# A change to a kernel

A Trainium2 kernel in raw Bass. Each change is traced through the code before it is run; then its result is given, and at the end why.

## The inputs

The reference program's inputs, by name, type and shape:

~~~text
L0_attn_x: float32 [4, 1024, 128]
L0_attn_Wq: float32 [128, 128]
L0_attn_Wk: float32 [128, 128]
L0_attn_Wv: float32 [128, 128]
L0_attn_Wo: float32 [128, 128]
L0_ffn_w_router: float32 [8, 128]
L0_ffn_w_gate: float32 [8, 352, 128]
L0_ffn_w_up: float32 [8, 352, 128]
L0_ffn_w_down: float32 [8, 128, 352]
~~~

## The kernel

This version passes the check below. Parts that the changes do not touch are left out, as marked.

~~~python
from contextlib import ExitStack
import numpy as np
import concourse.bass as bass
from concourse import mybir
ALU = mybir.AluOpType
ACT = mybir.ActivationFunctionType
AX = mybir.AxisListType
F32 = mybir.dt.float32
F32R = mybir.dt.float32r
BF16 = mybir.dt.bfloat16
U32 = mybir.dt.uint32
I32 = mybir.dt.int32
P = 128
B, S, D = 4, 1024, 128
JT = S // P
HJ = JT // 2
NHB = 2 * B
NT = B * JT
H, DH = 16, 8
HG = 4
NG = B * H // HG
GB = H // HG
NPART = 3
SROWS = NPART * NPART * DH
KROWS = P
VA = DH + 1
E, I = 8, 352
ST = 256
SJ = ST // P
TOP = 2
TB = 4
FT = 40
IC = [(0, 128), (128, 128), (256, I - 256)]
WCOL = 2 * I + 3 * P
EPS = 1e-6
LN_EPS = 1e-5
BIG = 3.0e38
QH = 512
QKCLIP = 5.0
SHIFT = (1.0 + 2.0 * (DH - 1) * QKCLIP * QKCLIP) / (2.0 * DH ** 0.5)
NIT = NG // 2
STEPS = 2 * 2 * JT
FFN0 = 2
FK = 8
NFFN = FT // FK
GU = 3 * FK
X_AT = (0, 3, 7, 11, 15, 18, 22, 26)
Y_AT = (5, 8, 12, 16, 20, 23, 27, 31)
GU_AT = {x + 1 + c: 3 * k + c for k, x in enumerate(X_AT) for c in range(3)}
class Stage:
    def __init__(self, lo, hi, qkv=(), wo=(), logits=(), ffn=False, late=None):
        self.lo, self.hi, self.ffn, self.carry, self.last = lo, hi, ffn, lo > 0, hi == NIT
        self.qkv, self.wo, self.late, self.logits = qkv, wo, late, logits
        uses = [(8 * n + 9, "o", n) for n in range(3)]
# ... lines 55 to 72 left out
    def use(self, kind, n=0):
        return self.uses.index((kind, n))
STAGES = [
# ... lines 76 to 81 left out
SPLIT_ACT = {1: "squares", 3: "roots", 5: "first", 7: "second"}
SPLIT_DVE = {2: "sums", 4: "time", 6: "rest", 8: "last"}
HEAD_USES = [("vT", 0)] + [("qkv", j) for j in range(HJ)] + [("part", t) for t in range(NPART)]
RANK_AT = 17
FIRST_TILES_AT = 22
HEAD_HB = 2
TAIL_USES = [("o", 3), ("aT", 0), ("proj", 0)]
K_SINH = 14
OUT_AT = (14, 19, 27)
EPI = ((0, 2 * JT), (2 * JT, 3 * JT), (3 * JT, 3 * JT + HJ), (3 * JT + HJ, NT))
def factorial(n):
    return 1.0 if n < 2 else n * factorial(n - 1)
def block_program(nc, x, wqkv, wo, wr, wpack, out):
# ... lines 95 to 97 left out
    qk_d = nc.dram_tensor("qk_parts", (2, B, GB, NPART, DH * HG, S), BF16, kind="Internal").ap()
    v_d = nc.dram_tensor("v_aug", (B, GB, P, JT, HG * VA), F32, kind="Internal").ap()
    xs_d = nc.dram_tensor("expert_in", (FT * ST, D), F32, kind="Internal").ap()
    ys_d = nc.dram_tensor("expert_out", (FT * ST, D), F32, kind="Internal").ap()
    xs_rows = xs_d.rearrange("(f p j) d -> f p j d", p=P, j=SJ)
    ys_rows = ys_d.rearrange("(f p j) d -> f p j d", p=P, j=SJ)
    with ExitStack() as ctx:
        def sb(name, shape, dt=F32):
            return ctx.enter_context(nc.sbuf_tensor(name, shape, dt))
        def sem(name):
            return ctx.enter_context(nc.semaphore(name))
        ps = ctx.enter_context(nc.psum_tensor("ps", [P, 8, 512], F32))
        x_all = sb("x_all", [P, B, JT, D])
        xn_all = sb("xn_all", [P, B, JT, D])
        v_all = sb("v_all", [P, B, JT, D])
        attn = sb("attn", [P, NIT, 2, JT, HG * DH])
        wproj = sb("wproj", [P, NHB, HJ, D])
        osb = sb("osb", [P, QH])[:]
        th = sb("th", [P, 2, ST])[:]
        ga = sb("ga", [P, 2, ST])[:]
        rows4 = sb("rows4", [P, HJ, D])[:]
        rT = sb("rT", [P, QH])[:]
        xs_hi, xs_lo = (sb(n, [P, ST], F32R)[:] for n in ("xs_hi", "xs_lo"))
        w_hi, w_lo = (sb(n, [P, 2, 2, P], F32R)[:] for n in ("w_hi", "w_lo"))
        stats = sb("stats", [P, JT, 6])
        mv = sb("mv", [P, NT, 2])
        ident = sb("ident", [P, P])
        identb = sb("identb", [P, P], BF16)
        wqkv_s = sb("wqkv_s", [P, 3 * D])
        wo_s = sb("wo_s", [P, D])
        wr_s = sb("wr_s", [P, E])
        col = {n: sb("c_" + n, [P, B, JT]) for n in (
            "sd", "rstd", "ss", "x0", "z", "zp", "m", "r", "a", "ln", "d", "d0", "dd", "q", "dn",
            "dne", "rec", "sc", "v0", "w1", "w2")}
        slot = [sb(f"slot{k}", [P, NT], U32) for k in range(TOP)]
        tile_expert = sb("tile_expert", [1, FT], I32)
        qk = sb("qk", [P, HJ, 2 * D])
        rest = sb("rest", [P, HJ, 2 * D])
        qss = sb("qss", [P, 2 * HJ * GB, HG])
        parts = sb("parts", [P, NPART, HJ, 2 * D], BF16)
        partT = sb("partT", [P, NPART, 2, HJ * P], BF16)
        vbuf = sb("vbuf", [P, GB, HJ, HG * VA])
        qst = [sb(f"qst{k}", [KROWS, HG, S], BF16) for k in range(2)]
        kst = [sb(f"kst{k}", [KROWS, HG, S], BF16) for k in range(2)]
        vst = [sb(f"vst{k}", [P, JT, HG * VA]) for k in range(2)]
        ex = sb("ex", [P, 2, HG, QH])
        orec = sb("orec", [P, HJ, HG])
        w_ex = [sb(f"w_ex{k}", [P, WCOL]) for k in range(TB)]
        xs_s = [sb(f"xs_s{k}", [P, SJ, D]) for k in range(TB)]
        ys_s = [sb(f"ys_s{k}", [P, SJ, D]) for k in range(TB)]
        hT = sb("hT", [P, 2, 3, ST])
        tiny = {n: sb("t_" + n, [P, NT]) for n in ("m1", "m2", "r1", "r2", "dm", "em", "s1")}
        iota_e = sb("iota_e", [P, E])
        iota_n = sb("iota_n", [P, B * S // ST])
        iota_t = sb("iota_t", [1, FT])
        cnt = {n: sb("n_" + n, [P, E]) for n in ("n", "tl", "ct", "off")}
        halves = sb("halves", [P, NT - JT])
        one_eps = sb("one_eps", [P, NT - JT])
        ln_eps = sb("ln_eps", [P, NT - JT])
# ... lines 157 to 166 left out
        rest_r = wproj[:].rearrange("p a j d -> p (a j d)")[0:1, 3328:]
        cmpt = rest_r[:, 0:FT * E].rearrange("p (f e) -> p f e", e=E)
        tef = rest_r[:, FT * E:FT * E + FT]
        def bank(n, dt=F32):
            return ps[:, n, :] if dt == F32 else ps[:, n, :].bitcast(dt)
        O_BANK, GU_BANK, LENT = 4, 5, 7
        names = """consts x_loaded w_loaded zeros_set zero_filled vbuf_ones stacks_zero
            stats_ready mv_ready sd_ready rstd_ready xn_ready clipped vsq_ready ss_ready
            xnT_psum xnT_ready head_logits logits_read
            chain_dve chain_roots ln_ready plus_one router_dve mask_ready rank_psum exp_dm slots_ready experts_ready scattered
            rows_ready lent_written lent_read qksq_ready qkss_ready q0_ready comp0
            p0_ready rest_ready p1_ready p2_ready part_stored v_stored
            scores_ready exp_done pv_done o_free o_rec
            xs_hi_ready w_hi_ready w_split gu_psum tanh_done gate_done h_ready
            norm2_ready norm_ready epi_dve fss_ready x0_ready y_added out_ready out_stored""".split()
        s = {n: sem(n) for n in names}
        stack_loaded = [sem(f"stack_loaded{k}") for k in range(2)]
        tile_loaded = [sem(f"tile_loaded{k}") for k in range(TB)]
        y_stored = [sem(f"y_stored{k}") for k in range(TB)]
        y_back = [sem(f"y_back{b}") for b in range(B)]
        NSTACK = 1 + NPART + 1
        def affine(i, a, c):
            return i * a + c
        def lent_base(sg, it):
            before = HEAD_HB * len(HEAD_USES) + sum(len(t.uses) * (t.hi - t.lo) for t in STAGES if t.hi <= sg.lo)
            return lambda c: affine(it, len(sg.uses), before - sg.lo * len(sg.uses) + c)
        def rows_base(sg, it):
            before = HEAD_HB + sum(t.nfill * (t.hi - t.lo) for t in STAGES if t.hi <= sg.lo)
            return lambda c: affine(it, sg.nfill, before - sg.lo * sg.nfill + c)
        LENT_ALL = HEAD_HB * len(HEAD_USES) + sum(len(t.uses) * (t.hi - t.lo) for t in STAGES)
        ROWS_ALL = HEAD_HB + sum(t.nfill * (t.hi - t.lo) for t in STAGES)
        def run(eng, body):
            for sg in STAGES:
                if sg.hi - sg.lo == 1:
                    body(sg, sg.lo)
                else:
                    with eng.Fori(sg.lo, sg.hi) as it:
                        body(sg, it)
        block = ctx.enter_context(nc.Block())
        @block.sync
        def _(sp):
            for k in range(TB):
                sp.sem_inc(y_stored[k], 16)
            sp.dma_start(x_all[:, 0], x_d[0]).then_inc(s["x_loaded"], 16)
            sp.dma_start(wqkv_s[:], wqkv).then_inc(s["w_loaded"], 16)
            sp.dma_start(wr_s[:], wr).then_inc(s["w_loaded"], 16)
            sp.dma_start(wo_s[:], wo).then_inc(s["w_loaded"], 16)
            for b in range(1, B):
                sp.wait_ge(s["x_loaded"], 16 * b)
                sp.dma_start(x_all[:, b], x_d[b]).then_inc(s["x_loaded"], 16)
            def store_v(b, half):
                sp.dma_start(v_d.rearrange("b g p (a j) n -> b a p g (j n)", a=2)[b, half],
                             vbuf[:].rearrange("p g j n -> p g (j n)")).then_inc(s["v_stored"], 16)
            def store_part(b, half, t):
                dst = qk_d.rearrange("w b g t n (a s) -> w b t a g n s", a=2)
                for w in range(2):
                    sp.dma_start(dst[w, b, t, half], partT[:, t, w, :]).then_inc(s["part_stored"], 16)
# ... lines 224 to 236 left out
            def load_tile(f, k):
                e = sp.value_load(tile_expert[0:1, bass.ds(f, 1)], min_val=0, max_val=E - 1)
                sp.dma_start(w_ex[k][:], wpack[e]).then_inc(tile_loaded[k], 16)
                sp.dma_start(xs_s[k][:], xs_rows[f]).then_inc(tile_loaded[k], 16)
# ... lines 241 to 256 left out
            def iteration(sg, it):
                lent = lent_base(sg, it)
                for st in range(STEPS):
                    if st == 1 and sg.carry:
                        sp.wait_ge(s["pv_done"], it * 4)
                        load_stack(it * 2 + 1, 1)
                    if sg.ffn and st in Y_AT:
                        k = Y_AT.index(st)
                        sp.wait_ge(s["lent_read"], lent(sg.use("y", k) + 1))
                        f = affine(it, FK, k - FFN0 * FK)
                        sp.dma_start(ys_rows[f], ys_s[k % TB][:]).then_inc(y_stored[k % TB], 16)
                        if sg.hi < FFN0 + NFFN or k < FK - TB:
                            load_tile(affine(it, FK, k - FFN0 * FK + TB), k % TB)
                    if sg.hi == FFN0 and st == FIRST_TILES_AT:
                        sp.wait_ge(s["experts_ready"], 1)
                        sp.wait_ge(s["scattered"], 16 * TOP * NT)
                        for k in range(TB):
                            load_tile(k, k)
                    for i, (offset, steps, parts_at) in enumerate(sg.qkv):
                        hb = it + offset
                        if st == steps[-1]:
                            sp.wait_ge(s["lent_read"], lent(sg.use("qkv", (i, HJ - 1)) + 1))
                            store_v(hb // 2, hb % 2)
                        if st in parts_at:
                            t = parts_at.index(st)
                            sp.wait_ge(s["lent_read"], lent(sg.use("part", (i, t)) + 1))
                            store_part(hb // 2, hb % 2, t)
                    if st == sg.late:
                        sp.wait_ge(s["pv_done"], it * 4 + 2)
                        if sg.qkv:
                            sp.wait_ge(s["part_stored"], affine(it, 32 * NPART, 3 * 32 * NPART))
                            sp.wait_ge(s["v_stored"], affine(it, 16, 3 * 16))
                        load_stack(it * 2 + 2, 0)
            run(sp, iteration)
# ... lines 291 to 295 left out
        def _(pool):
# ... lines 297 to 305 left out
            g.memset(ln_eps[:], LN_EPS).then_inc(c, 1)
            pool.wait_ge(c, 8)
            eye = dict(compare_op=ALU.not_equal, fill=1.0, base=0, pattern=[[-1, P]], channel_multiplier=1)
            g.affine_select(out=ident[:], in_=ident[:], **eye).then_inc(c, 1)
# ... lines 310 to 318 left out
            g.memset(vbuf[:], 1.0).then_inc(s["vbuf_ones"], 1)
            pool.wait_ge(s["vbuf_ones"], 1)
            for i, stack in enumerate((kst[0], qst[0], kst[1], qst[1])):
                g.memset(stack[64:KROWS], 0.0).then_inc(s["stacks_zero"], 1)
                pool.wait_ge(s["stacks_zero"], i + 1)
            g.memset(zeros, 0.0).then_inc(s["zeros_set"], 1)
            def root(out, x, done, plus=None, count=None):
                n = int(np.prod(x.shape[1:]))
                if plus is not None:
                    g.tensor_tensor(out, x, plus[:, 0:n], ALU.add).then_inc(s["plus_one"], 1)
                    pool.wait_ge(s["plus_one"], count)
                    x = out
                g.tensor_tensor(out, x, halves[:, 0:n], ALU.pow).then_inc(done, 1)
            def number(n, t0, t1):
                return col[n][:].rearrange("p b j -> p (b j)")[:, t0:t1]
            pool.wait_ge(s["mv_ready"], B)
            root(number("sd", JT, NT), mv[:, JT:NT, 1], s["sd_ready"], ln_eps, 1)
            for b in range(1, B):
                pool.wait_ge(s["clipped"], b + 1)
                pool.wait_ge(s["ss_ready"], b)
                v = v_all[:, b, :, 1:]
                g.tensor_tensor(vsq[:, :, 1:], v, v, ALU.mult).then_inc(s["vsq_ready"], 1)
            pool.wait_ge(s["ss_ready"], B)
            root(number("x0", JT, NT), number("ss", JT, NT), s["chain_roots"], one_eps, 2)
            pool.wait_ge(s["chain_dve"], 13 + 3)
            root(number("r", JT, NT), number("m", JT, NT), s["chain_roots"])
            pool.wait_ge(s["chain_dve"], 13 + 7)
            root(number("dn", JT, NT), number("q", JT, NT), s["chain_roots"])
            pool.wait_ge(s["slots_ready"], TOP)
            pool.wait_ge(s["zero_filled"], 16 * (FT * ST * D // P // 1024))
            rows = xn_all[:].rearrange("p b j d -> p (b j) d")
            for t in range(NT):
                for k in range(TOP):
                    g.indirect_dma_start(xs_d, bass.IndirectOffsetOnAxis(ap=slot[k][:, t:t + 1], axis=0),
                                         rows[:, t, :], None).then_inc(s["scattered"], 16)
            for k in range(TB):
                pool.wait_ge(y_stored[k], 16 + 16 * FT // TB)
            pool.wait_ge(s["scattered"], 16 * TOP * NT)
            for t in range(NT):
                for k, dst in ((0, xn_all), (1, v_all)):
                    g.indirect_dma_start(dst[:].rearrange("p b j d -> p (b j) d")[:, t, :], None, ys_d,
                                         bass.IndirectOffsetOnAxis(ap=slot[k][:, t:t + 1], axis=0)
                                         ).then_inc(y_back[t // JT], 16)
        @block.scalar
        def _(act):
            A = nc.scalar.activation
            def number(n, t0, t1):
                return col[n][:].rearrange("p b j -> p (b j)")[:, t0:t1]
            def deviation(t0, t1):
                act.wait_ge(s["mv_ready"], t1 // JT)
                A(number("sd", t0, t1), mv[:, t0:t1, 1], ACT.Sqrt, bias=LN_EPS).then_inc(s["sd_ready"], 1)
            def log_map(part, group, t0, t1):
                if part == "x0":
                    act.wait_ge(s["ss_ready"], t1 // JT)
                    A(number("x0", t0, t1), number("ss", t0, t1), ACT.Sqrt, bias=1.0 + EPS).then_inc(s["chain_roots"], 1)
                elif part == "roots":
                    act.wait_ge(s["chain_dve"], 13 * group + 3)
                    A(number("r", t0, t1), number("m", t0, t1), ACT.Sqrt).then_inc(s["chain_roots"], 1)
                    act.wait_ge(s["chain_dve"], 13 * group + 7)
                    A(number("dn", t0, t1), number("q", t0, t1), ACT.Sqrt).then_inc(s["chain_roots"], 1)
                else:
                    act.wait_ge(s["chain_dve"], 13 * group + 8)
                    A(number("ln", t0, t1), number("a", t0, t1), ACT.Ln).then_inc(s["ln_ready"], 1)
# ... lines 382 to 386 left out
            def split(part, hb):
                if part == "squares":
                    A(rest[:], qk[:], ACT.Square).then_inc(s["qksq_ready"], 1)
                elif part == "roots":
                    act.wait_ge(s["qkss_ready"], hb + 1)
                    A(qss[:], qss[:], ACT.Sqrt, bias=1.0 + EPS).then_inc(s["q0_ready"], 1)
                elif part == "first":
                    act.wait_ge(s["comp0"], affine(hb, 2, 2))
                    A(parts[:, 0], qk[:], ACT.Copy).then_inc(s["p0_ready"], 1)
                else:
                    act.wait_ge(s["rest_ready"], hb + 1)
                    A(parts[:, 1], rest[:], ACT.Copy).then_inc(s["p1_ready"], 1)
# ... lines 399 to 402 left out
            def iteration(sg, it):
                for st in range(STEPS):
                    for hp in range(2):
                        act.wait_ge(s["scores_ready"], affine(it, 2 * STEPS, 2 * st + hp + 1))
                        A(ex[:, st % 2, 2 * hp:2 * hp + 2, :], ps[:, 2 * hp:2 * hp + 2, :], ACT.Exp,
                          scale=DH ** -0.5, bias=SHIFT).then_inc(s["exp_done"], 1)
                        if hp == 0 and sg.ffn and st - 1 in GU_AT:
                            n = GU_AT[st - 1]
                            m = IC[n % 3][1]
                            act.wait_ge(s["gu_psum"], affine(it, GU, n + 1 - FFN0 * GU))
                            A(th[0:m, n % 2, :], bank(GU_BANK + n % 2)[0:m, 0:ST], ACT.Tanh,
                              scale=0.5).then_inc(s["tanh_done"], 1)
                    for i, (offset, steps, _) in enumerate(sg.qkv):
                        if st == steps[-1] + 1:
                            act.wait_ge(s["lent_read"], lent_base(sg, it)(sg.use("qkv", (i, HJ - 1)) + 1))
                        if st - steps[-1] in SPLIT_ACT:
                            split(SPLIT_ACT[st - steps[-1]], it + offset)
                    if sg.lo == 0:
                        if st == 20:
                            log_map("log", 1, JT, NT)
                        if st == 19:
                            act.wait_ge(s["mask_ready"], 2)
                            A(tiny["em"][:], tiny["dm"][:], ACT.Exp).then_inc(s["exp_dm"], 1)
                    if sg.lo == NIT - 2:
                        if st == 8:
                            norms(0)
                        if st == 19:
                            time_parts(0)
                    if sg.last:
                        if st in (6, 29):
                            norms({6: 1, 29: 2}[st])
                        if st == 12:
                            time_parts(1)
            def norms(group):
                act.wait_ge(s["norm2_ready"], group + 1)
                A(number("sd", *EPI[group]), number("q", *EPI[group]), ACT.Sqrt).then_inc(s["norm_ready"], 1)
            def time_parts(group):
                act.wait_ge(s["fss_ready"], group + 1)
                A(number("x0", *EPI[group]), number("ss", *EPI[group]), ACT.Sqrt, bias=1.0 + EPS
                  ).then_inc(s["x0_ready"], 1)
# ... lines 443 to 447 left out
        def _(dve):
            V = nc.vector
            tiles = lambda v: v.rearrange("p b j d -> p (b j) d")
            number = lambda n: col[n][:].rearrange("p b j -> p (b j)")
            def token_stats(b):
                dve.wait_ge(s["x_loaded"], 16 * (b + 1))
                if b:
                    dve.wait_ge(s["mv_ready"], b)
                for j in range(JT):
                    ins = V.bn_stats(stats[:, j], x_all[:, b, j])
                ins.then_inc(s["stats_ready"], 1)
                dve.wait_ge(s["stats_ready"], b + 1)
                for j in range(JT):
                    ins = V.bn_aggr(mv[:, b * JT + j], stats[:, j])
                ins.then_inc(s["mv_ready"], 1)
            def inverse_deviation(group, t0, t1):
                dve.wait_ge(s["sd_ready"], group + 1)
                V.reciprocal(number("rstd")[:, t0:t1], number("sd")[:, t0:t1]).then_inc(s["rstd_ready"], 1)
                dve.wait_ge(s["rstd_ready"], group + 1)
            def normalise(b):
                for t in range(b * JT, (b + 1) * JT):
                    ins = V.tensor_scalar(tiles(xn_all[:])[:, t], tiles(x_all[:])[:, t], mv[:, t, 0:1],
                                          number("rstd")[:, t:t + 1], ALU.subtract, ALU.mult)
                ins.then_inc(s["xn_ready"], 1)
                dve.wait_ge(s["xn_ready"], b + 1)
                V.tensor_scalar(v_all[:, b], xn_all[:, b], 8.0, -8.0, ALU.min, ALU.max).then_inc(s["clipped"], 1)
            def turn_xn(b):
                if b:
                    dve.wait_ge(s["logits_read"], b)
                for half in range(2):
                    dve.wait_ge(s["xnT_psum"], 2 * b + half + 1)
                    V.tensor_copy(xnT[:, half * QH:(half + 1) * QH], bank(GU_BANK + half)).then_inc(s["xnT_ready"], 1)
            def keep_logits(b, src):
                return V.tensor_copy(rt["logit"][:, b * JT * E:(b + 1) * JT * E], src[:, 0:JT * E]
                                     ).then_inc(s["logits_read"], 1)
            def sum_v(b):
                dve.wait_ge(s["vsq_ready"], b + 1)
                V.tensor_reduce(col["ss"][:, b], vsq[:, :, 1:], AX.X, ALU.add).then_inc(s["ss_ready"], 1)
            done = [0]
            def link(ins):
                done[0] += 1
                ins.then_inc(s["chain_dve"], 1)
                dve.wait_ge(s["chain_dve"], done[0])
            def log_map(part, group, t0, t1):
                C = {n: number(n)[:, t0:t1] for n in col}
# ... lines 493 to 522 left out
            def fill_v(hb):
                t = bass.ds(hb * HJ, HJ)
                V.tensor_tensor(rows4[:, :, 1:], tiles(v_all[:])[:, t, 1:],
                                number("sc")[:, t].unsqueeze(2).to_broadcast((P, HJ, D - 1)), ALU.mult)
                V.tensor_copy(rows4[:, :, 0], number("v0")[:, t]).then_inc(s["rows_ready"], 1)
            def read_qkv(src, j):
                V.tensor_scalar(qk[:, j, :], src[:, 0:2 * D], QKCLIP, -QKCLIP, ALU.min, ALU.max)
                V.tensor_copy(vbuf[:, :, j, :].rearrange("p g (h c) -> p g h c", h=HG)[:, :, :, 0:DH],
                              src[:, 2 * D:3 * D].rearrange("p (g h c) -> p g h c", g=GB, h=HG)
                              ).then_inc(s["lent_read"], 1)
# ... lines 533 to 535 left out
            def split(part, hb):
                if part == "sums":
                    dve.wait_ge(s["qksq_ready"], hb + 1)
                    V.tensor_reduce(qss[:], sums, AX.X, ALU.add).then_inc(s["qkss_ready"], 1)
                elif part == "time":
                    dve.wait_ge(s["q0_ready"], hb + 1)
                    V.tensor_scalar(wgc[:, :, 0, :, 0, :], tq[:, :, 0], -1.0, None, ALU.mult).then_inc(s["comp0"], 1)
                    V.tensor_copy(wgc[:, :, 1, :, 0, :], tq[:, :, 1]).then_inc(s["comp0"], 1)
                elif part == "rest":
                    dve.wait_ge(s["p0_ready"], hb + 1)
                    V.tensor_tensor(rest[:], qk[:], parts[:, 0], ALU.subtract).then_inc(s["rest_ready"], 1)
                else:
                    dve.wait_ge(s["p1_ready"], hb + 1)
                    V.tensor_tensor(parts[:, 2], rest[:], parts[:, 1], ALU.subtract).then_inc(s["p2_ready"], 1)
            def part_copy(src, t):
                V.tensor_copy(partT[:, t].rearrange("p w s -> p (w s)"), src).then_inc(s["lent_read"], 1)
# ... lines 552 to 574 left out
            def R(ins):
                steps[0] += 1
                ins.then_inc(s["router_dve"], 1)
                dve.wait_ge(s["router_dve"], steps[0])
# ... lines 579 to 581 left out
            T = {n: t[:] for n, t in tiny.items()}
            N = {n: t[:] for n, t in cnt.items()}
            def best_expert(best, oh, key, src):
                R(V.tensor_reduce(T[best], te(src), AX.X, ALU.max))
                R(V.tensor_tensor(te("eq"), te(src), by_e(T[best]), ALU.is_equal))
                R(V.tensor_tensor(te("eq"), te("eq"), iota_te, ALU.mult))
                R(V.tensor_reduce(T[key], te("eq"), AX.X, ALU.max))
                R(V.tensor_tensor(te(oh), iota_te, by_e(T[key]), ALU.is_equal))
            def choose_first():
                dve.wait_ge(s["logits_read"], B)
                dve.wait_ge(s["consts"], 14)
                best_expert("m1", "oh1", "r1", "logit")
            def choose_second():
                R(V.scalar_tensor_tensor(out=rt["l2"], in0=rt["oh1"], scalar=-BIG, in1=rt["logit"], op0=ALU.mult,
                                         op1=ALU.add))
                best_expert("m2", "oh2", "r2", "l2")
            def choices():
                V.tensor_tensor(et("mask").rearrange("p e t -> p t e"), te("oh1"), te("oh2"), ALU.add
                                ).then_inc(s["mask_ready"], 1)
                V.tensor_tensor(T["dm"], T["m2"], T["m1"], ALU.subtract).then_inc(s["mask_ready"], 1)
            def counts():
                dve.wait_ge(s["rank_psum"], 1)
                R(V.tensor_copy(rt["tot"], bank(GU_BANK)[:, 0:E * NT]))
                R(V.tensor_tensor_scan(rt["incl"], one8[:], rt["tot"], 0.0, ALU.mult, ALU.add))
                R(V.tensor_tensor(rt["excl"], rt["incl"], rt["tot"], ALU.subtract))
            def expert_offsets():
                R(V.tensor_tensor(N["n"], et("incl")[:, :, NT - 1], et("excl")[:, :, 0], ALU.subtract))
                R(V.tensor_tensor(cmp16, N["n"].unsqueeze(2).to_broadcast((P, E, ni)),
                                  iota_n[:].unsqueeze(1).to_broadcast((P, E, ni)), ALU.is_gt))
                R(V.tensor_reduce(N["tl"], cmp16, AX.X, ALU.add))
                R(V.tensor_tensor_scan(N["ct"], one8[:, 0:E], N["tl"], 0.0, ALU.mult, ALU.add))
                R(V.tensor_tensor(N["off"], N["ct"], N["tl"], ALU.subtract))
                R(V.scalar_tensor_tensor(out=N["off"], in0=N["off"], scalar=float(ST), in1=et("excl")[:, :, 0],
                                         op0=ALU.mult, op1=ALU.subtract))
            def ranks():
                R(V.tensor_tensor(et("excl"), et("excl"), by_t(N["off"]), ALU.add))
                R(V.tensor_tensor(rt["rk"], rt["excl"], bank(GU_BANK)[:, E * NT:2 * E * NT], ALU.add))
            def slots(k, oh):
                R(V.tensor_tensor(te("s1p"), te(oh), et("rk").rearrange("p e t -> p t e"), ALU.mult))
                R(V.tensor_reduce(T["s1"], te("s1p"), AX.X, ALU.add))
                V.tensor_copy(slot[k][:], T["s1"]).then_inc(s["slots_ready"], 1)
                dve.wait_ge(s["slots_ready"], k + 1)
            def tile_experts():
                R(V.tensor_tensor(cmpt, iota_t[:].unsqueeze(2).to_broadcast((1, FT, E)),
                                  N["ct"][0:1].unsqueeze(1).to_broadcast((1, FT, E)), ALU.is_ge))
                R(V.tensor_reduce(tef, cmpt, AX.X, ALU.add))
                V.tensor_scalar(tile_expert[:], tef, float(E - 1), None, ALU.min).then_inc(s["experts_ready"], 1)
            def expert_weights():
                dve.wait_ge(s["exp_dm"], 1)
                R(V.tensor_scalar(T["s1"], T["em"], 1.0, None, ALU.add))
                R(V.reciprocal(number("w1"), T["s1"]))
                R(V.tensor_tensor(number("w2"), T["em"], number("w1"), ALU.mult))
# ... lines 634 to 666 left out
            def L(ins):
                links[0] += 1
                ins.then_inc(s["epi_dve"], 1)
                dve.wait_ge(s["epi_dve"], links[0])
            def sum_squares(t0, t1):
                L(V.tensor_tensor(esq[:, 0:t1 - t0, 1:], wp[:, t0:t1, 1:], wp[:, t0:t1, 1:], ALU.mult))
                L(V.tensor_reduce(number("ss")[:, t0:t1], esq[:, 0:t1 - t0, 1:], AX.X, ALU.add))
            def norm_squares(group):
                t0, t1 = EPI[group]
                V.tensor_scalar(number("q")[:, t0:t1], number("ss")[:, t0:t1], 0.0, EPS, ALU.max, ALU.add
                                ).then_inc(s["norm2_ready"], 1)
            def sinh_factor(group):
                t0, t1 = EPI[group]
                F = {n: number(n)[:, t0:t1] for n in col}
# ... lines 681 to 691 left out
            def scale_clip(t0, t1):
                w = wp[:, t0:t1]
                L(V.tensor_tensor(w, w, number("sc")[:, t0:t1].unsqueeze(2).to_broadcast((P, t1 - t0, D)), ALU.mult))
                L(V.tensor_scalar(w, w, 8.0, -8.0, ALU.min, ALU.max))
                sum_squares(t0, t1)
            def set_time(group):
                t0, t1 = EPI[group]
                dve.wait_ge(s["x0_ready"], group + 1)
                L(V.tensor_copy(wp[:, t0:t1, 0], number("x0")[:, t0:t1]))
            def add_attention(t0, t1):
                L(V.tensor_tensor(xt[:, t0:t1], xt[:, t0:t1], wp[:, t0:t1], ALU.add))
            def add_experts(b):
                dve.wait_ge(y_back[b], 16 * TOP * JT)
                for k, (y, w) in enumerate(((y1, "w1"), (y2, "w2"))):
                    for t in range(b * JT, (b + 1) * JT):
                        ins = V.scalar_tensor_tensor(out=xt[:, t], in0=y[:, t], scalar=number(w)[:, t:t + 1],
                                                     in1=xt[:, t], op0=ALU.mult, op1=ALU.add)
                    ins.then_inc(s["y_added"], 1)
                    dve.wait_ge(s["y_added"], b * TOP + k + 1)
# ... lines 711 to 755 left out
            def copy_sums(it, n):
                dve.wait_ge(s["pv_done"], affine(it, 4, n + 1))
                V.tensor_copy(osb, bank(O_BANK)).then_inc(s["o_free"], 1)
            def read_sums(it, n):
                o = bank(LENT).rearrange("p (t h r) -> p t h r", t=HJ, h=HG)
                V.reciprocal(orec[:], o[:, :, :, DH]).then_inc(s["o_rec"], 1)
                dve.wait_ge(s["o_rec"], affine(it, 4, n + 1))
                t0 = n % 2 * HJ
                V.tensor_tensor(attn[:, it, n // 2, t0:t0 + HJ, :].rearrange("p t (h c) -> p t h c", h=HG),
                                o[:, :, :, 0:DH], orec[:].unsqueeze(3).to_broadcast((P, HJ, HG, DH)),
                                ALU.mult).then_inc(s["lent_read"], 1)
            def fill_a(hb):
                heads = attn[:].rearrange("p (b a) c (f j) d -> p b a c f j d", a=2, f=2)
                for a in range(2):
                    ins = V.tensor_copy(rows4.rearrange("p j (a c d) -> p a c j d", a=2, c=2)[:, a],
                                        heads[:, hb // 2, a, :, hb % 2])
                ins.then_inc(s["rows_ready"], 1)
            def split_weights(it, n):
                k, (i0, m) = n // 3, IC[n % 3]
                dve.wait_ge(tile_loaded[k % TB], affine(it, 32 * FK // TB, 32 * (k // TB + 1) - FFN0 * 32 * FK // TB))
                w = w_ex[k % TB][:, 0:2 * I].rearrange("p (u i) -> p u i", u=2)[:, :, i0:i0 + m]
                V.tensor_copy(w_hi[:, n % 2, :, 0:m], w).then_inc(s["w_hi_ready"], 1)
                dve.wait_ge(s["w_hi_ready"], affine(it, GU, n + 1 - FFN0 * GU))
                V.tensor_tensor(w_lo[:, n % 2, :, 0:m], w, w_hi[:, n % 2, :, 0:m].bitcast(F32), ALU.subtract
                                ).then_inc(s["w_split"], 1)
            def iteration(sg, it):
                lent = lent_base(sg, it)
                for st in range(STEPS):
                    if st == 0 and sg.carry:
                        copy_sums(it - 1, 3)
                    if st and st % JT == 0:
                        copy_sums(it, st // JT - 1)
                    for use in sg.at[st]:
                        kind, n = sg.uses[use]
                        dve.wait_ge(s["lent_written"], lent(use + 1))
                        if kind == "x":
                            V.tensor_copy(xs_hi, bank(LENT)[:, 0:ST]).then_inc(s["xs_hi_ready"], 1)
                            dve.wait_ge(s["xs_hi_ready"], affine(it, FK, n + 1 - FFN0 * FK))
                            V.tensor_tensor(xs_lo, bank(LENT)[:, 0:ST], xs_hi.bitcast(F32), ALU.subtract
                                            ).then_inc(s["lent_read"], 1)
                        elif kind == "y":
                            dve.wait_ge(y_stored[n % TB], affine(it, 16 * FK // TB, 16 * (n // TB + 1)
                                                                 - FFN0 * 16 * FK // TB))
                            V.tensor_copy(ys_s[n % TB][:].rearrange("p j d -> p (j d)"), bank(LENT)[:, 0:ST]
                                          ).then_inc(s["lent_read"], 1)
                        elif kind == "o":
                            read_sums(it - 1 if n == 3 else it, n)
                        elif kind in ("vT", "aT"):
                            V.tensor_copy(rT, bank(LENT)).then_inc(s["lent_read"], 1)
                        elif kind == "qkv":
                            if n[1] == 0:
                                dve.wait_ge(s["v_stored"], (it + sg.qkv[n[0]][0]) * 16)
                                dve.wait_ge(s["rest_ready"], it + sg.qkv[n[0]][0])
                            read_qkv(bank(LENT), n[1])
                        elif kind == "part":
                            if n[1] == 0:
                                dve.wait_ge(s["part_stored"], (it + sg.qkv[n[0]][0]) * (32 * NPART))
                            part_copy(bank(LENT, BF16), n[1])
                        elif kind == "logits":
                            keep_logits(n, bank(LENT))
                            dve.wait_ge(s["logits_read"], n + 1)
                            dve.sem_inc(s["lent_read"], 1)
                        else:
                            V.tensor_copy(wproj[:, it + sg.wo[n][0]].rearrange("p j d -> p (j d)"), bank(LENT)
                                          ).then_inc(s["lent_read"], 1)
                    if st in sg.fill:
# ... lines 822 to 824 left out
                        else:
                            dve.wait_ge(s["lent_read"], lent(sum(len(sg.at[i]) for i in range(st + 1))))
                            fill_a(it + offset)
                    if sg.ffn and st - 1 in GU_AT:
                        n = GU_AT[st - 1]
                        m = IC[n % 3][1]
                        gu = bank(GU_BANK + n % 2)
                        dve.wait_ge(s["tanh_done"], affine(it, GU, n + 1 - FFN0 * GU))
                        V.scalar_tensor_tensor(out=ga[0:m, n % 2], in0=th[0:m, n % 2], scalar=1.0, in1=gu[0:m, 0:ST],
                                               op0=ALU.add, op1=ALU.mult).then_inc(s["gate_done"], 1)
                        dve.wait_ge(s["gate_done"], affine(it, GU, n + 1 - FFN0 * GU))
                        V.scalar_tensor_tensor(out=hT[0:m, n // 3 % 2, n % 3], in0=ga[0:m, n % 2], scalar=0.5,
                                               in1=gu[0:m, ST:2 * ST], op0=ALU.mult, op1=ALU.mult
                                               ).then_inc(s["h_ready"], 1)
                    if sg.ffn and st + 1 in GU_AT:
                        split_weights(it, GU_AT[st + 1])
                    for offset, steps_at, _ in sg.qkv:
                        if st - steps_at[-1] in SPLIT_DVE:
                            split(SPLIT_DVE[st - steps_at[-1]], it + offset)
                    if sg.lo == 0:
                        first_iteration_step(st)
                    if sg.lo == NIT - 2:
                        exp_map_step(st)
                    if sg.last:
                        last_iteration_step(st)
# ... lines 850 to 855 left out
            dve.wait_ge(s["lent_written"], LENT_ALL + 2)
            V.tensor_copy(rT, bank(LENT)).then_inc(s["lent_read"], 1)
            dve.wait_ge(s["lent_written"], LENT_ALL + 3)
            V.tensor_copy(wproj[:, NHB - 1].rearrange("p j d -> p (j d)"), bank(LENT)).then_inc(s["lent_read"], 1)
            dve.wait_ge(s["lent_read"], LENT_ALL + 3)
            sum_squares(*EPI[3])
# ... lines 862 to 872 left out
        def _(pe):
            M = nc.tensor.matmul
            def transposes(dst, src, n):
                for j in range(n):
                    last = nc.tensor.transpose(dst[:, j * P:(j + 1) * P], src[:, j, :], ident[:])
                return last
            pe.wait_ge(s["consts"], 14)
            pe.wait_ge(s["w_loaded"], 48)
            def turn_xn(b):
                pe.wait_ge(s["xn_ready"], b + 1)
                if b:
                    pe.wait_ge(s["xnT_ready"], 2 * b)
                for half in range(2):
                    transposes(bank(GU_BANK + half), xn_all[:, b, half * HJ:], HJ).then_inc(s["xnT_psum"], 1)
            def logits(b, dst):
                pe.wait_ge(s["xnT_ready"], 2 * b + 2)
                for j in range(JT):
                    last = M(dst[:, j * E:(j + 1) * E], xnT[:, j * P:(j + 1) * P], wr_s[:], start=True, stop=True)
                return last
            turn_xn(0)
            logits(0, bank(0)).then_inc(s["head_logits"], 1)
            def qkv(dst, j):
                return M(dst[:, 0:3 * D], rT[:, j * P:(j + 1) * P], wqkv_s[:], start=True, stop=True)
            def part_transposes(dst, t, hb):
                pe.wait_ge(s[f"p{t}_ready"], hb + 1)
                for w in range(2):
                    for j in range(HJ):
                        last = nc.tensor.transpose(dst[:, (w * HJ + j) * P:(w * HJ + j + 1) * P],
                                                   parts[:, t, j, w * D:(w + 1) * D], identb[:])
                return last
# ... lines 903 to 918 left out
            def rank():
                pe.wait_ge(s["mask_ready"], 1)
                M(bank(GU_BANK)[:, 0:E * NT], ones[:], rt["mask"], start=True, stop=True)
                M(bank(GU_BANK)[:, E * NT:2 * E * NT], tri[:], rt["mask"], start=True, stop=True
                  ).then_inc(s["rank_psum"], 1)
            def weigh(it, st):
                par, kb = st // (2 * JT), st % JT
                if kb == 0:
                    pe.wait_ge(s["o_free"], affine(it, 4, st // JT + 1))
                for h in range(HG):
                    last = M(bank(O_BANK)[32 * h:32 * h + VA, :], vst[par][:, kb, h * VA:(h + 1) * VA],
                             ex[:, st % 2, h, :], start=(kb == 0), stop=(kb == JT - 1))
                if kb == JT - 1:
                    last.then_inc(s["pv_done"], 1)
            def iteration(sg, it):
                lent, rows = lent_base(sg, it), rows_base(sg, it)
                def scores(st):
                    par, qh, kb = st // (2 * JT), st // JT % 2, st % JT
                    if st % (2 * JT) == 0:
                        pe.wait_ge(stack_loaded[par], affine(it, 16 * NSTACK, 16 * NSTACK))
                    for hp in range(2):
                        if st or sg.carry:
                            pe.wait_ge(s["exp_done"], affine(it, 2 * STEPS, 2 * st + hp - 1))
                        for h in (2 * hp, 2 * hp + 1):
                            last = M(ps[:, h, :], kst[par][:, h, kb * P:(kb + 1) * P],
                                     qst[par][:, h, qh * QH:(qh + 1) * QH], start=True, stop=True)
                        last.then_inc(s["scores_ready"], 1)
                def lent_bank(use):
                    kind, n = sg.uses[use]
                    pe.wait_ge(s["lent_read"], lent(use))
                    if kind == "x":
                        pe.wait_ge(tile_loaded[n % TB], affine(it, 32 * FK // TB, 32 * (n // TB + 1)
                                                               - FFN0 * 32 * FK // TB))
                        last = transposes(bank(LENT), xs_s[n % TB], SJ)
                    elif kind == "y":
                        pe.wait_ge(s["h_ready"], affine(it, GU, 3 * n + 3 - FFN0 * GU))
                        for j in range(SJ):
                            for c, (i0, m) in enumerate(IC):
# ... lines 957 to 959 left out
                    elif kind == "o":
                        pe.wait_ge(s["o_free"], affine(it, 4, 1 if n == 3 else n + 2))
                        last = transposes(bank(LENT), osb.rearrange("p (j d) -> p j d", d=P), HJ)
                    elif kind in ("vT", "aT"):
                        pe.wait_ge(s["rows_ready"], rows(sg.filling[kind, n] + 1))
                        last = transposes(bank(LENT), rows4, HJ)
                    elif kind == "qkv":
                        last = qkv(bank(LENT), n[1])
                    elif kind == "part":
                        last = part_transposes(bank(LENT, BF16), n[1], it + sg.qkv[n[0]][0])
                    elif kind == "logits":
                        last = logits(n, bank(LENT))
                    else:
                        last = project()
                    last.then_inc(s["lent_written"], 1)
                def gate_up(n):
                    k, c = n // 3, n % 3
                    m = IC[c][1]
                    if c == 0:
                        pe.wait_ge(s["lent_read"], lent(sg.use("x", k) + 1))
                    if n > 1:
                        pe.wait_ge(s["h_ready"], affine(it, GU, n - 1 - FFN0 * GU))
                    pe.wait_ge(s["w_split"], affine(it, GU, n + 1 - FFN0 * GU))
                    for u in range(2):
                        hi, lo = (w[:, n % 2, u, 0:m] for w in (w_hi, w_lo))
                        for i, (w, rows) in enumerate(((hi, xs_hi), (hi, xs_lo), (lo, xs_hi))):
                            last = M(bank(GU_BANK + n % 2)[0:m, u * ST:(u + 1) * ST], w, rows,
                                     start=(i == 0), stop=(i == 2))
                    last.then_inc(s["gu_psum"], 1)
                for st in range(STEPS):
                    scores(st)
                    if st:
                        weigh(it, st - 1)
                    elif sg.carry:
                        weigh(it - 1, STEPS - 1)
                    if sg.ffn and st in GU_AT:
                        gate_up(GU_AT[st])
                    for use in sg.at[st]:
                        lent_bank(use)
                    if st in sg.logits:
                        turn_xn(1 + sg.logits.index(st))
                    if sg.lo == 0 and st == RANK_AT:
                        rank()
            def project():
                for j in range(HJ):
                    last = M(bank(LENT)[:, j * P:(j + 1) * P], rT[:, j * P:(j + 1) * P], wo_s[:], start=True, stop=True)
                return last
            run(pe, iteration)
# ... lines 1008 to 1010 left out
            pe.wait_ge(s["o_free"], NIT * 4 + 1)
            transposes(bank(LENT), osb.rearrange("p (j d) -> p j d", d=P), HJ).then_inc(s["lent_written"], 1)
            pe.wait_ge(s["lent_read"], LENT_ALL + 1)
            pe.wait_ge(s["rows_ready"], ROWS_ALL + 1)
            transposes(bank(LENT), rows4, HJ).then_inc(s["lent_written"], 1)
            pe.wait_ge(s["lent_read"], LENT_ALL + 2)
            project().then_inc(s["lent_written"], 1)
def kernel(L0_attn_x, L0_attn_Wq, L0_attn_Wk, L0_attn_Wv, L0_attn_Wo, L0_ffn_w_router, L0_ffn_w_gate, L0_ffn_w_up,
# ... lines 1019 to 1033 left out
    aps = [nc.dram_tensor(k, v.shape, mybir.dt.from_np(v.dtype), kind="ExternalInput").ap() for k, v in arrays.items()]
    out = nc.dram_tensor("out", (B, S, D), F32, kind="ExternalOutput").ap()
# ... lines 1036 to 1039 left out
~~~

## The check

Each version is built for the chip and then run in the instruction-level simulator with its race detector on. The run must end, and the outputs must be finite and agree with the reference within bounds. A version can fail by a data race, a semaphore race, a deadlock, NaN or inf, wrong values, a read of memory that it has not written, or a refusal by the build. The simulator fills memory that was never written with NaN and refuses most reads of bytes that still belong to an earlier tile.

## Change 1, to the kernel above

~~~diff
--- before.py
+++ after.py
@@ -118,7 +118,7 @@
         rows4 = sb("rows4", [P, HJ, D])[:]
         rT = sb("rT", [P, QH])[:]
         xs_hi, xs_lo = (sb(n, [P, ST], F32R)[:] for n in ("xs_hi", "xs_lo"))
-        w_hi, w_lo = (sb(n, [P, 2, 2, P], F32R)[:] for n in ("w_hi", "w_lo"))
+        w_hi, w_lo = (sb(n, [P, 3, 2, P], F32R)[:] for n in ("w_hi", "w_lo"))
         stats = sb("stats", [P, JT, 6])
         mv = sb("mv", [P, NT, 2])
         ident = sb("ident", [P, P])
@@ -774,9 +774,9 @@
                 k, (i0, m) = n // 3, IC[n % 3]
                 dve.wait_ge(tile_loaded[k % TB], affine(it, 32 * FK // TB, 32 * (k // TB + 1) - FFN0 * 32 * FK // TB))
                 w = w_ex[k % TB][:, 0:2 * I].rearrange("p (u i) -> p u i", u=2)[:, :, i0:i0 + m]
-                V.tensor_copy(w_hi[:, n % 2, :, 0:m], w).then_inc(s["w_hi_ready"], 1)
+                V.tensor_copy(w_hi[:, n % 3, :, 0:m], w).then_inc(s["w_hi_ready"], 1)
                 dve.wait_ge(s["w_hi_ready"], affine(it, GU, n + 1 - FFN0 * GU))
-                V.tensor_tensor(w_lo[:, n % 2, :, 0:m], w, w_hi[:, n % 2, :, 0:m].bitcast(F32), ALU.subtract
+                V.tensor_tensor(w_lo[:, n % 3, :, 0:m], w, w_hi[:, n % 3, :, 0:m].bitcast(F32), ALU.subtract
                                 ).then_inc(s["w_split"], 1)
             def iteration(sg, it):
                 lent = lent_base(sg, it)
@@ -785,6 +785,8 @@
                         copy_sums(it - 1, 3)
                     if st and st % JT == 0:
                         copy_sums(it, st // JT - 1)
+                    if sg.ffn and st + 1 in GU_AT:
+                        split_weights(it, GU_AT[st + 1])
                     for use in sg.at[st]:
                         kind, n = sg.uses[use]
                         dve.wait_ge(s["lent_written"], lent(use + 1))
@@ -836,8 +838,6 @@
                         V.scalar_tensor_tensor(out=hT[0:m, n // 3 % 2, n % 3], in0=ga[0:m, n % 2], scalar=0.5,
                                                in1=gu[0:m, ST:2 * ST], op0=ALU.mult, op1=ALU.mult
                                                ).then_inc(s["h_ready"], 1)
-                    if sg.ffn and st + 1 in GU_AT:
-                        split_weights(it, GU_AT[st + 1])
                     for offset, steps_at, _ in sg.qkv:
                         if st - steps_at[-1] in SPLIT_DVE:
                             split(SPLIT_DVE[st - steps_at[-1]], it + offset)
@@ -981,7 +981,7 @@
                         pe.wait_ge(s["h_ready"], affine(it, GU, n - 1 - FFN0 * GU))
                     pe.wait_ge(s["w_split"], affine(it, GU, n + 1 - FFN0 * GU))
                     for u in range(2):
-                        hi, lo = (w[:, n % 2, u, 0:m] for w in (w_hi, w_lo))
+                        hi, lo = (w[:, n % 3, u, 0:m] for w in (w_hi, w_lo))
                         for i, (w, rows) in enumerate(((hi, xs_hi), (hi, xs_lo), (lo, xs_hi))):
                             last = M(bank(GU_BANK + n % 2)[0:m, u * ST:(u + 1) * ST], w, rows,
                                      start=(i == 0), stop=(i == 2))
~~~

### Trace

1. Hunks in order.
 - `w_hi`/`w_lo` grow from `[P, 2, 2, P]` to `[P, 3, 2, P]` F32R in SBUF.
 - `split_weights` writes slot `n % 3`, formerly `n % 2`.
 - The `split_weights` call moves ahead of the `sg.at[st]` uses and of the gate.
 - The old call, after the gate, goes.
 - `gate_up` reads slot `n % 3`; its PSUM bank stays `GU_BANK + n % 2`.

2. Step numbers. X_AT gives `GU_AT` steps 1,2,3 for n=0..2, 4,5,6 for n=3..5, 8,9,10, 12,13,14, 16,17,18, 19,20,21, 23,24,25, and 27,28,29 for n=21..23. DVE splits n at at(n)-1 and gates n at at(n)+1. GU = 24 is a multiple of 3, so n restarts on slot 0 in each iteration.

3. Can split n overwrite a slot that PE still reads? Slot n%3 was last read by `gate_up(n-3)`. At n=3 the split runs at st 3; gate 0 ran at st 2 and waited `tanh_done`, whose ACT instruction waited `gu_psum` for n=0. At n=12 the split is at st 15, and gate 9 (at 12) ran at st 13. At n=23 the split is at st 28, and gate 20 (at 21) ran at st 22. Across the loop edge, n=0 follows gate 21 at st 28, n=1 follows gate 22 at st 29, n=2 follows gate 23 at st 30. The line `dve.wait_ge(s["tanh_done"], ...)` closes it; with two slots the moved call would have lost exactly this wait.

4. Does PE read the slot that was written? `gate_up(n)` waits `w_split` at n+1 and indexes `n % 3`, as the writer does. Within the split, the `w_hi_ready` wait still separates the copy from the subtraction. Counts remain in n order, so their values are unchanged.

5. Can the earlier tile wait deadlock? For k=4 the split is at st 15 and needs the load SP issues at Y_AT[0]=5; for k=7 it is st 26 against Y_AT[3]=16. Next iteration's k=0 needs the load at st 20, k=3 that at st 31, used at st 11. First tiles are issued at st 22 of iteration 1. Each later load depends on y reads at earlier DVE steps; none depends on the uses now behind the split. Where `at` is filled lies in omitted lines.

6. Is `xs_hi` or `w_ex` exposed? At st 3 PE issues `gate_up(2)` before the x,1 transposes, and the DVE x copy still waits `lent_written`. The Trainium skill, on TensorE, states that matmuls complete in program order. `w_ex[k % TB]` is reloaded only after the y,k `lent_read`, which needs `h_ready` of 3k+2 and hence all three splits. Both close.

7. Is there room? Growth is 2 tensors × 2 × 128 × 4 = 2,048 bytes per partition. Old sum in bytes:
 - x_all, xn_all, v_all, attn, wproj: 5 × 16,384 = 81,920.
 - osb, th, ga, rows4, rT: 10,240, giving 92,160; xs_hi/lo 2,048, w_hi/lo 4,096, giving 98,304.
 - stats 192, mv 256, ident 512, identb 256, wqkv_s 1,536, wo_s 512, wr_s 32: 101,600.
 - 21 col × 128 = 2,688, slots 256, tile_expert 160: 104,704.
 - qk 4,096, rest 4,096, qss 512: 113,408; parts and partT 6,144 each: 125,696; vbuf 2,304: 128,000.
 - qst and kst 4 × 8,192: 160,768; vst 2,304, ex 16,384, orec 64: 179,520.
 - w_ex 4 × 4,352: 196,928; xs_s and ys_s 4,096 each: 205,120; hT 6,144: 211,264.
 - tiny 896, iota_e 32, iota_n 64, iota_t 160, cnt 128, three 96-byte columns 288: 212,832.

8. Against the limit. The Trainium skill's SBUF page gives 224 KiB active per partition less 16 KiB of DMA-descriptor scratch, about 208 KiB, or 212,992 bytes. The old printed sum leaves 160 bytes. The new one is 214,880, over by 1,888. Omitted lines 157 to 166 can only add allocations, not take any away. The line `rest_r = wproj[:]...[0:1, 3328:]`, which borrows space for the small `cmpt`, agrees with a full SBUF. The scratch is needed here: `g.indirect_dma_start` generates descriptors on GPSIMD.

9. Weighing. Slot rotation, semaphore counts and the moved wait all hold by steps 3 to 6. The allocation in step 7 exceeds the space on every schedule and is met before any instruction runs. The remaining doubt is whether the builder's limit is exactly 208 KiB. The forecast is a refusal by the build for lack of SBUF space.

Verdict before the run: the build refuses it (chance of passing: 9 in 100).

### Result

The version was refused by the build.

~~~text
AssertionError: ran out of SBUF while allocating tensor hT (dt.float32[128, 2, 3, 256]); need 6144B, have 5664B (base=223680, top=229344)
  line 1036, in kernel: block_program(nc, *aps, out)
  line 148, in block_program: hT = sb("hT", [P, 2, 3, ST])
  line 106, in sb: return ctx.enter_context(nc.sbuf_tensor(name, shape, dt))
~~~

## Trying a fix

Steps 7 and 8 found this: the third slots of `w_hi` and `w_lo` add 2,048 bytes. The message places the refusal at `hT`: 223,680 + 6,144 exceeds 229,344. The printed tensors after it need 1,568 more, so a repair must free 2,048 bytes; `ga` occupies exactly that.

~~~diff
--- before.py
+++ after.py
@@ -115,5 +115,5 @@
         osb = sb("osb", [P, QH])[:]
         th = sb("th", [P, 2, ST])[:]
-        ga = sb("ga", [P, 2, ST])[:]
+        ga = th
         rows4 = sb("rows4", [P, HJ, D])[:]
         rT = sb("rT", [P, QH])[:]
~~~

The total returns to the space that the passing version used. The gate then updates `th` in place, element by element, after `tanh_done`; `gate_done` still precedes the second product. `gate_up(n)` waits for `h_ready` of n-2, and the y,7 use waits for all 24, so no later tanh overwrites a live value. The remaining risk is a left-out line that borrows both `th` and `ga` as scratch at once. Chance of passing: 84 in 100.

The patched version passed the check.

The run confirms that sharing `th` frees enough SBUF and that the whole of change 1 then passes; the patched version was not run on a chip. The patch cures the fault for the check. It gives up the separate `ga` buffer and no part of the change; the printed waits already ordered the reuse. The forecast's doubt concerned left-out lines.

## Why change 1 failed

The rule that decides the case comes from the message: each allocation, and so all of them together, must end by the top. Before the change nothing but an exact fit protected these lines. The allocations ended at the top with no byte to spare, so any growth had to be paid for by an equal saving elsewhere.

On a chip. The build refuses this version, so no program exists and nothing reaches a chip.

The trace in hindsight. The forecast was right, and step 7 with step 8 decided it: the printed sum of 212,832 bytes is correct. Step 3 has a false figure: "gate 20 (at 21) ran at st 22". By `GU_AT`, and by step 2's own list, n=20 is at step 25 and its gate runs at st 26; that is still before the split of n=23 at st 28, so the step's conclusion stands. Step 8 has two false figures. "leaves 160 bytes": by the message's base and top the old kernel leaves 0. "over by 1,888": the whole excess is 2,048. Step 8 left open that the omitted lines 157 to 166 might add allocations; as the old kernel passed with nothing left, they add no SBUF. The result settles step 9's doubt about the builder's limit, which lies slightly under 208 KiB for these tensors. Step 5 rested partly on the omitted `sg.at`, as it said. The refusal tested none of steps 3 to 6; the patched version keeps the slot rotation and the moved call, and its pass agrees with their conclusions.

To carry over. When a change adds or enlarges an SBUF tensor in a kernel whose SBUF is nearly full, add up every printed allocation in bytes against active space less the DMA scratch, and treat a remainder of a few hundred bytes as possibly nothing.
